# A change to a kernel

A Trainium2 kernel in raw Bass. Each change is traced through the code before it is run; then its result is given, and at the end why.

## The inputs

From the reference program:

~~~python
kernel_name = 'mk_vit_tower_postln_d4_tok_img768_r4_233254'
~~~

The reference program's inputs, by name, type and shape:

~~~text
x: float32 [32, 3, 84, 84]
L0_tok_offset_w: float32 [512, 3, 16, 16]
L0_tok_offset_b: float32 [512]
L0_tok_dconv_w: float32 [192, 3, 16, 16]
L0_tok_bn_gamma: float32 [192]
L0_tok_bn_beta: float32 [192]
L0_attn_Wq: float32 [192, 192]
L0_attn_Wkv: float32 [192, 192]
L0_attn_Wo_ctx: float32 [192, 192]
L0_attn_bo_ctx: float32 [192]
L0_attn_Wo_lat: float32 [192, 192]
L0_attn_bo_lat: float32 [192]
L0_attn_ln_g: float32 [16]
L0_attn_ln_b: float32 [16]
L0_ffn_Wg: float32 [192, 8]
L0_ffn_W1: float32 [8, 192, 1024]
L0_ffn_W2: float32 [8, 512, 192]
L1_attn_Wq: float32 [768, 192]
L1_attn_bq: float32 [768]
L1_attn_Wk: float32 [192, 192]
L1_attn_bk: float32 [192]
L1_attn_Wv: float32 [192, 192]
L1_attn_bv: float32 [192]
L1_attn_A: float32 [16, 16]
L1_attn_id_bias: float32 [48, 16]
L1_attn_sink_scalars: float32 [48, 1, 1]
L1_attn_v_nulls: float32 [4, 192]
L1_attn_Wo: float32 [4, 192, 192]
L1_attn_bo: float32 [4, 192]
L1_ffn_Wg: float32 [8, 192]
L1_ffn_bg: float32 [8]
L1_ffn_Wqkv: float32 [576, 192]
L1_ffn_bqkv: float32 [576]
L1_ffn_Wproj: float32 [192, 192]
L1_ffn_bproj: float32 [192]
L1_ffn_A: float32 [8, 16, 192]
L1_ffn_ba: float32 [8, 16]
L1_ffn_Bm: float32 [8, 576, 16]
L1_ffn_bb: float32 [8, 576]
L2_attn_qkv_w: float32 [576, 192]
L2_attn_proj_w: float32 [192, 192]
L2_attn_proj_b: float32 [192]
L2_ffn_gate_weight: float32 [16, 192]
L2_ffn_Wg: float32 [16, 768, 192]
L2_ffn_Wu: float32 [16, 768, 192]
L2_ffn_Wd: float32 [16, 192, 768]
L2_ffn_Ws_g: float32 [384, 192]
L2_ffn_Ws_u: float32 [384, 192]
L2_ffn_Ws_d: float32 [192, 384]
L3_attn_Wq: float32 [192, 192]
L3_attn_bq: float32 [192]
L3_attn_Wk: float32 [192, 192]
L3_attn_bk: float32 [192]
L3_attn_Wv: float32 [192, 192]
L3_attn_bv: float32 [192]
L3_attn_Wp: float32 [192, 192]
L3_attn_bp: float32 [192]
L3_ffn_W_qkv: float32 [576, 192]
L3_ffn_b_qkv: float32 [576]
L3_ffn_W_gate: float32 [8, 192]
L3_ffn_b_gate: float32 [8]
L3_ffn_A: float32 [8, 16, 192]
L3_ffn_B_lora: float32 [8, 576, 16]
L3_ffn_W_proj: float32 [192, 192]
L3_ffn_b_proj: float32 [192]
~~~

## The kernel

This version passes the check below. Parts that the changes do not touch are left out, as marked.

~~~python
from contextlib import ExitStack, contextmanager
import numpy as np
import concourse.bass as bass
from concourse import mybir
F32 = mybir.dt.float32
U32 = mybir.dt.uint32
TO_INTEGER = 1.5 * 2 ** 23
ALU = mybir.AluOpType
ACT = mybir.ActivationFunctionType
AX_X = mybir.AxisListType.X
IMAGES, TOKENS, DIM = 32, 25, 192
HEADS, HEAD_DIM = 12, 16
QUAD = 32
IMG_PER_TILE = 4
P = QUAD * IMG_PER_TILE
TILES = IMAGES // IMG_PER_TILE
# ... lines 17 to 30 left out
        self.moments = self.sb("moments", [P, TILES, 6])
        self.mean_var = self.sb("mean_var", [P, TILES, 2])
        self.rstd = self.sb("rstd", [P, TILES, 1])
        self.mean = self.mean_var[:, :, 0:1]
        self.identity = self.sb("identity", [P, P])
        self.eps = self.sb("eps", [P, 1])
        self.is_pad = self.sb("is_pad", [P, 1])
        self.minus_half = self.sb("minus_half", [P, 1])
    def sb(self, name, shape):
        return self.scope.enter_context(self.nc.sbuf_tensor(self.prefix + name, shape, F32))
    @contextmanager
    def scratch(self):
        outer = self.scope
        with ExitStack() as self.scope:
            yield
        self.scope = outer
    def keep(self, name, make):
        if name not in self.kept:
            self.kept[name] = make()
        return self.kept[name]
    def sem(self, name):
        s = self.nc.alloc_semaphore(name=self.prefix + name)
        self.sems.append(s)
        return s
    @contextmanager
    def stage(self, name):
        outer, self.sems = self.sems, []
        self.prefix = name
        with self.scratch():
            yield
        self.nc.clear_and_free_semaphores(self.sems)
        self.nc.all_engine_barrier()
        self.prefix, self.sems = "", outer
def setup(tw):
    nc = tw.nc
    zeroed, ready = tw.sem("identity_zeroed"), tw.sem("identity_ready")
    with nc.Block() as block:
        @block.gpsimd
        def _(pool):
            nc.gpsimd.memset(tw.identity[:], 0.0).then_inc(zeroed, 1)
            nc.gpsimd.memset(tw.eps[:], LN_EPS)
            nc.gpsimd.memset(tw.minus_half[:], -0.5)
            pool.wait_ge(zeroed, 1)
            nc.gpsimd.affine_select(out=tw.identity[:], in_=tw.identity[:], compare_op=ALU.not_equal, fill=1.0,
                                    base=0, pattern=[[-1, P]], channel_multiplier=1).then_inc(ready, 1)
            pool.wait_ge(ready, 1)
class TokenNorm:
    def __init__(self, tw, name):
        self.tw = tw
        self.counted, self.aggregated, self.logged, self.rooted = (tw.sem(name + x) for x in ("_norm_counted", "_norm_aggregated", "_norm_logged", "_norm_rooted"))
    def count(self, dve, t):
        tw = self.tw
        tw.nc.vector.bn_stats(tw.moments[:, t, :], tw.y[:, t, :]).then_inc(self.counted, 1)
        if t:
            dve.wait_ge(self.counted, t)
            tw.nc.vector.bn_aggr(tw.mean_var[:, t - 1, :], tw.moments[:, t - 1, :]).then_inc(self.aggregated, 1)
    def end_count(self, dve):
        tw = self.tw
        dve.wait_ge(self.counted, TILES)
        tw.nc.vector.bn_aggr(tw.mean_var[:, TILES - 1, :], tw.moments[:, TILES - 1, :]).then_inc(self.aggregated, 1)
        dve.wait_ge(self.aggregated, TILES)
    def root(self, act):
        tw = self.tw
        tw.nc.scalar.preload_act_table_set("natural_log_exp_and_others")
        act.wait_ge(self.aggregated, TILES)
        tw.nc.scalar.activation(tw.rstd[:], tw.mean_var[:, :, 1:2], ACT.Ln, bias=tw.eps[:]).then_inc(self.logged, 1)
        act.wait_ge(self.logged, 1)
        tw.nc.scalar.activation(tw.rstd[:], tw.rstd[:], ACT.Exp, scale=-0.5).then_inc(self.rooted, 1)
        act.wait_ge(self.rooted, 1)
def rope_attention(tw, name, w, fetch):
    nc = tw.nc
    norm_of = TokenNorm(tw, name)
    PAIRS = TILES // 2
    IMAGES_2 = 2 * IMG_PER_TILE
    PAIR_TOKENS = IMAGES_2 * TOKENS
    WIDE = 4 * (HEAD_DIM + 1)
    CONTEXT = TOKENS + (TOKENS - LATENT)
    KINDS = (slice(0, CONTEXT), slice(CONTEXT, TOKENS))
    FIRST_Q, FIRST_K, LAST = 0, 1, 2
    scale = HEAD_DIM ** -0.5
# ... lines 111 to 116 stand in the diff
    v_in_psum, v_squared, v_summed, v_logged, v_inverse, v_spread, v_ready = (tw.sem(name + x) for x in ("_v_in_psum", "_v_squared", "_v_summed", "_v_logged", "_v_inverse", "_v_spread", "_v_ready"))
    scores_in_psum, masked, row_max, shifted, probs_ready = (tw.sem(name + x) for x in ("_scores_in_psum", "_masked", "_row_max", "_shifted", "_probs"))
    pT_in_psum, pT_ready = tw.sem(name + "_pT_in_psum"), tw.sem(name + "_pT_ready")
    out_in_psum, inv_ready, out_ready = tw.sem(name + "_out_in_psum"), tw.sem(name + "_inv_ready"), tw.sem(name + "_out_ready")
    outT_in_psum, outT_ready = tw.sem(name + "_outT_in_psum"), tw.sem(name + "_outT_ready")
    y_in_psum, y_ready = tw.sem(name + "_y_in_psum"), tw.sem(name + "_y_ready")
    with ExitStack() as ctx:
        def sb(nm, shape):
            return ctx.enter_context(nc.sbuf_tensor(name + nm, shape, F32))
        def pb(nm, shape):
            return ctx.enter_context(nc.psum_tensor(name + nm, shape, F32))
        hT = sb("hT", [P, 2, HALVES, 2, P])
        parts = sb("parts", [P, 2, 3, 2, PAIR_TOKENS])
        kr = sb("kr", [P, 2, 2, IMAGES_2, QUAD])
        qT = sb("qT", [P, 2, 2, IMAGES_2, QUAD])
        kd = sb("kd", [P, 2, 2, IMAGES_2, 4, QUAD])
        v_square = sb("v_square", [P, IMG_PER_TILE * GROUPS * HEAD_DIM])
        v_rstd = sb("v_rstd", [P, 2, IMG_PER_TILE * GROUPS])
        v_rstd_wide = sb("v_rstd_wide", [P, 2, IMG_PER_TILE * GROUPS, 4])
        v_heads = sb("v_heads", [P, 4, IMG_PER_TILE, GROUPS, 4, HEAD_DIM + 1])
        probs = sb("probs", [P, 2, GROUPS, 4, QUAD])
        pT = sb("pT", [P, 2, GROUPS, P])
        top = sb("top", [P, 2, HEADS])
        inv_sum = sb("inv_sum", [P, 2, HEADS])
        out = sb("out", [P, 2, DIM])
        outT = sb("outT", [P, 2, 2, HALVES, IMG_PER_TILE, QUAD])
        bank_v = [pb("bank_v0", [P, 512]), pb("bank_v1", [P, 512])]
        bank_a, bank_b = pb("bank_a", [P, 512]), pb("bank_b", [P, 512])
        bank_s, bank_t, bank_o = pb("bank_s", [P, 2, 512]), pb("bank_t", [P, 512]), pb("bank_o", [P, 512])
        v_cols = IMG_PER_TILE * GROUPS * HEAD_DIM
        ps_v = [bank[:, 0:v_cols].rearrange("p (x d) -> p x d", d=HEAD_DIM) for bank in bank_v]
        ps_hT = bank_a[0:HALF, 0:2 * P]
        group_cols = 4 * TOKENS
        score_at = [(0, 0), (1, 0), (0, group_cols)]
        ps_even = bank_s[:, 0, 0:2 * group_cols].rearrange("p (g a n) -> p g a n", g=2, n=TOKENS)
        ps_odd = bank_s[:, 1:2, 0:group_cols].rearrange("p g (a n) -> p g a n", n=TOKENS)
        ps_o = bank_o[:, 0:GROUPS * WIDE].rearrange("p (h d) -> p h d", d=HEAD_DIM + 1)
        ps_outT = bank_t[0:HALF, 0:HALVES * P]
        ps_y = bank_o[:, 0:DIM]
        ps_bias = bank_o[HALF:HALF + 1, 0:2 * DIM]
        bank_of = {FIRST_K: bank_b, LAST: bank_a, FIRST_Q: bank_b}
        def by_image(x):
            return x.rearrange("p (i n) -> p i n", n=TOKENS)
        block = ctx.enter_context(nc.Block())
        block.sync(fetch)
        @block.tensor
        def _(pe):
            def turn_tokens(t):
                if t:
                    pe.wait_ge(hT_ready, t)
                if t >= 2:
                    pe.wait_ge(turned[LAST], t // 2)
                for k in range(HALVES):
                    mm = nc.tensor.transpose(ps_hT[:, k * P:(k + 1) * P], tw.y[:, t, k * HALF:(k + 1) * HALF], tw.identity[:])
                mm.then_inc(hT_in_psum, 1)
            def project(f, b):
                pe.wait_ge(hT_ready, 2 * f + 2)
                if not f:
                    pe.wait_ge(tokens_cleared, 1)
                if b == FIRST_Q:
                    pe.wait_ge(turned[FIRST_K], f + 1)
                elif f:
                    pe.wait_ge(turned[FIRST_Q if b == FIRST_K else LAST], f)
                for turn in range(2):
                    for k in range(HALVES):
                        tokens = hT[:, f % 2, k].rearrange("q z (j n) -> q (z j) n", n=QUAD)[:, :, 0:TOKENS]
                        mm = nc.tensor.matmul(bank_of[b][:, turn * PAIR_TOKENS:(turn + 1) * PAIR_TOKENS], w["qk"][:, k, b, turn, :], tokens,
                                              start=(k == 0), stop=(k == 1))
                mm.then_inc(in_psum[b], 1)
            def project_values(t):
                f, z = t // 2, t % 2
                pe.wait_ge(k_wide, f + 1)
                pe.wait_ge(k_ready, f + 1)
                if t >= 2:
# ... lines 191 to 201 stand in the diff
                pe.wait_ge(rotated[FIRST_Q], f + 1)
                pe.wait_ge(k_wide, f + 1)
                pe.wait_ge(k_ready, f + 1)
                if t:
                    pe.wait_ge(masked, 2 * t)
                for g in range(GROUPS):
                    rows = slice(half, P) if g == 1 else slice(0, half)
                    bank, at = score_at[g]
                    for j in range(IMG_PER_TILE):
                        mm = nc.tensor.matmul(bank_s[QUAD * j:QUAD * (j + 1), bank, at:at + group_cols], qT[rows, f % 2, g // 2, z * IMG_PER_TILE + j, :],
                                              kd[rows, f % 2, g // 2, z * IMG_PER_TILE + j, :, 0:TOKENS], start=True, stop=True)
                mm.then_inc(scores_in_psum, 1)
            def turn_probs(t):
                pe.wait_ge(probs_ready, t + 1)
                if t >= 2:
                    pe.wait_ge(outT_ready, t - 1)
                for g in range(GROUPS):
                    mm = nc.tensor.transpose(bank_t[:, g * P:(g + 1) * P], probs[:, t % 2, g].rearrange("p a n -> p (a n)"), tw.identity[:])
                mm.then_inc(pT_in_psum, 1)
            def mix_values(t):
                pe.wait_ge(pT_ready, t + 1)
                pe.wait_ge(v_ready, t + 1)
                if t >= 2:
                    pe.wait_ge(y_ready, t - 1)
                elif not t:
                    pe.wait_ge(folded, 2)
                for g in range(GROUPS):
                    for j in range(IMG_PER_TILE):
                        at = slice(QUAD * j, QUAD * (j + 1))
                        mm = nc.tensor.matmul(bank_o[at, g * WIDE:(g + 1) * WIDE], pT[:, t % 2, g, at], v_heads[:, t % 4, j, g, :, :], start=True, stop=True)
                mm.then_inc(out_in_psum, 1)
            def turn_out(t):
                pe.wait_ge(out_ready, t + 1)
                pe.wait_ge(pT_ready, min(t + 2, TILES))
                if t:
                    pe.wait_ge(outT_ready, t)
                for k in range(HALVES):
                    mm = nc.tensor.transpose(ps_outT[:, k * P:(k + 1) * P], out[:, t % 2, k * HALF:(k + 1) * HALF], tw.identity[:])
                mm.then_inc(outT_in_psum, 1)
            def project_out(t):
                pe.wait_ge(outT_ready, t + 1)
                pe.wait_ge(out_ready, min(t + 2, TILES))
                if t:
                    pe.wait_ge(y_ready, t)
                else:
                    pe.wait_ge(scaled_out, 2)
                for c in range(2):
                    for k in range(HALVES):
                        mm = nc.tensor.matmul(ps_y, outT[:, t % 2, c, k].rearrange("q j n -> q (j n)"), w["proj"][:, c, k, :],
                                              start=(c == 0 and k == 0), stop=(c == 1 and k == 1))
                mm.then_inc(y_in_psum, 1)
            turn_tokens(0)
            turn_tokens(1)
            for i in range(-2, TILES + 2):
                f, z = i // 2 + 1, i % 2
                ahead = f < PAIRS
                if 0 <= i < TILES:
                    score(i)
                if 1 <= i <= TILES:
                    turn_probs(i - 1)
                if ahead and z == 0:
                    project(f, FIRST_K)
                    project(f, LAST)
                if 1 <= i <= TILES:
                    mix_values(i - 1)
                if ahead and z == 0:
                    project(f, FIRST_Q)
                if i >= 2:
                    turn_out(i - 2)
                if i == -2:
                    for c in range(2):
                        for k in range(HALVES):
                            mm = nc.tensor.matmul(ps_bias[:, c * DIM:(c + 1) * DIM], w["shift"][:], w["proj"][0:HALF, c, k, :], start=(k == 0), stop=(k == 1))
                    mm.then_inc(folded, 1)
                if f + 1 < PAIRS:
                    turn_tokens(2 * f + 2 + z)
                if 0 <= i + 1 < TILES:
                    project_values(i + 1)
                if i >= 2:
                    project_out(i - 2)
        @block.vector
        def _(dve):
            nc.vector.memset(hT[HALF:P], 0.0).then_inc(tokens_cleared, 1)
            nc.vector.memset(qT[:, :, :, :, TOKENS:QUAD], 0.0)
            nc.vector.memset(kd[:, :, :, :, :, TOKENS:QUAD].rearrange("p z b i a n -> p (z b i a) n"), 0.0).then_inc(ends_cleared, 1)
# ... lines 287 to 315 left out
            def shift(t):
                dve.wait_ge(scores_in_psum, t + 1)
                dve.wait_ge(probs_cleared, 1)
# ... lines 319 to 342 left out
                norm_of.count(dve, t)
            def fold_norm():
                dve.wait_ge(folded, 1)
                bias = w["proj"][HALF:HALF + 1, :, 0, :]
                nc.vector.tensor_tensor(bias, bias, ps_bias.rearrange("q (c n) -> q c n", c=2), ALU.add).then_inc(folded, 1)
                rows = w["proj"][0:HALF].rearrange("q c k n -> q (c k n)")
                nc.vector.tensor_scalar(rows, rows, w["gain"][:], None, ALU.mult).then_inc(scaled_out, 2)
            for i in range(-2, TILES + 2):
                f, z = i // 2 + 1, i % 2
                ahead = f < PAIRS
                if 0 <= i < TILES:
                    sum_values(i)
                    shift(i)
                if ahead and z == 0:
                    turn(f, FIRST_K)
                    turn(f, LAST)
                if 1 <= i <= TILES:
                    divide(i - 1)
                if ahead and z == 0:
                    turn(f, FIRST_Q)
                if 0 <= i < TILES:
                    store_values(i)
                if i == -1:
                    fold_norm()
                if i >= 2:
                    add_residual(i - 2)
            norm_of.end_count(dve)
        @block.scalar
        def _(act):
            def store_tokens(t):
                act.wait_ge(hT_in_psum, t + 1)
                f, z = t // 2, t % 2
                if f >= 2:
                    act.wait_ge(in_psum[FIRST_Q], f - 1)
                nc.scalar.copy(hT[0:HALF, f % 2, :, z, :], ps_hT.rearrange("q (k n) -> q k n", n=P)).then_inc(hT_ready, 1)
            def square_values(t):
                act.wait_ge(v_in_psum, t + 1)
                if t:
                    act.wait_ge(v_summed, t)
                nc.scalar.activation(v_square[:], bank_v[t % 2][:, 0:v_cols], ACT.Square).then_inc(v_squared, 1)
            def invert_values(t):
                act.wait_ge(v_summed, t + 1)
                nc.scalar.activation(v_rstd[:, t % 2, :], v_rstd[:, t % 2, :], ACT.Ln, scale=1.0 / HEAD_DIM, bias=tw.eps[:]).then_inc(v_logged, 1)
                act.wait_ge(v_logged, t + 1)
                nc.scalar.activation(v_rstd[:, t % 2, :], v_rstd[:, t % 2, :], ACT.Exp, scale=-0.5).then_inc(v_inverse, 1)
            def exponent(t):
                act.wait_ge(shifted, t + 1)
                x = probs[:, t % 2, :, :, 0:TOKENS].rearrange("p g a n -> p (g a) n")
                nc.scalar.activation(x, x, ACT.Exp, scale=scale).then_inc(probs_ready, 1)
            def store_probs(t):
                act.wait_ge(pT_in_psum, t + 1)
                if t >= 2:
                    act.wait_ge(out_in_psum, t - 1)
                nc.scalar.copy(pT[:, t % 2].rearrange("p g n -> p (g n)"), bank_t[:, 0:GROUPS * P]).then_inc(pT_ready, 1)
            def store_out(t):
                act.wait_ge(outT_in_psum, t + 1)
                act.wait_ge(ones_ready, 1)
                if t >= 2:
                    act.wait_ge(y_in_psum, t - 1)
                for c, kind in enumerate(KINDS):
                    last = nc.scalar.copy(outT[0:HALF, t % 2, c, :, :, kind], ps_outT.rearrange("q (k j n) -> q k j n", k=HALVES, n=QUAD)[:, :, :, kind])
                last.then_inc(outT_ready, 1)
            nc.scalar.preload_act_table_set("natural_log_exp_and_others")
            store_tokens(0)
            store_tokens(1)
            for i in range(-2, TILES + 2):
                f, z = i // 2 + 1, i % 2
                if 0 <= i < TILES:
                    square_values(i)
                if 1 <= i <= TILES:
                    store_probs(i - 1)
                if 0 <= i < TILES:
                    invert_values(i)
                    exponent(i)
                if i >= 2:
                    store_out(i - 2)
                if f + 1 < PAIRS:
                    store_tokens(2 * f + 2 + z)
            norm_of.root(act)
        @block.gpsimd
# ... lines 423 to 428 stand in the diff
            everything, low, high = slice(0, P), slice(0, half), slice(half, P)
            for f in range(PAIRS):
                pool.wait_ge(turned[FIRST_K], f + 1)
                if f >= 2:
                    pool.wait_ge(scores_in_psum, 2 * f - 2)
                    pool.wait_ge(v_in_psum, 2 * f - 2)
                add(everything, kr, f, FIRST_K).then_inc(rotated[FIRST_K], 1)
                pool.wait_ge(turned[LAST], f + 1)
                pool.wait_ge(rotated[FIRST_K], f + 1)
                add(high, kr, f, LAST).then_inc(rotated[LAST], 1)
                pool.wait_ge(rotated[LAST], f + 1)
                shape = [half, IMAGES_2, 4, TOKENS]
                nc.gpsimd.tensor_tensor(kd[0:half, f % 2, 1, :, :, 0:TOKENS], kr[half:P, f % 2, 1, :, 0:TOKENS].unsqueeze(2).to_broadcast(shape),
                                        w["head_mask"][half:P, :].unsqueeze(1).unsqueeze(3).to_broadcast(shape), ALU.mult).then_inc(k_ready, 1)
                pool.wait_ge(k_ready, f + 1)
                shape = [P, IMAGES_2, 4, TOKENS]
                nc.gpsimd.tensor_tensor(kd[:, f % 2, 0, :, :, 0:TOKENS], kr[:, f % 2, 0, :, 0:TOKENS].unsqueeze(2).to_broadcast(shape),
                                        w["head_mask"][:].unsqueeze(1).unsqueeze(3).to_broadcast(shape), ALU.mult).then_inc(k_wide, 1)
                pool.wait_ge(k_wide, f + 1)
                add(low, qT, f, LAST).then_inc(last_q_rotated, 1)
                pool.wait_ge(last_q_rotated, f + 1)
                pool.wait_ge(turned[FIRST_Q], f + 1)
                add(everything, qT, f, FIRST_Q).then_inc(rotated[FIRST_Q], 1)
                pool.wait_ge(rotated[FIRST_Q], f + 1)
def attention(tw, name, kind, w, given=None):
    nc = tw.nc
    norm_of = TokenNorm(tw, name)
    PAIRS = TILES // 2
    PAIR_TOKENS = 2 * IMG_PER_TILE * TOKENS
    WIDE = 4 * (HEAD_DIM + 1)
    scale = HEAD_DIM ** -0.5
    adapted, unit = kind == "adapted", kind == "unit"
    ROWS = (HALF + 1, w["rows"]) if adapted else (P, P)
    normed, hT_in_psum, hT_ready = tw.sem(name + "_normed"), tw.sem(name + "_hT_in_psum"), tw.sem(name + "_hT_ready")
    ends_cleared = tw.sem(name + "_ends_cleared")
    ones_ready, cleared, centred = tw.sem(name + "_ones"), tw.sem(name + "_cleared"), tw.sem(name + "_centred")
    down_in_psum, mix_ready = tw.sem(name + "_down_in_psum"), tw.sem(name + "_mix_ready")
    a_in_psum, b_in_psum = tw.sem(name + "_a_in_psum"), tw.sem(name + "_b_in_psum")
    squared, sums_in_psum, logged, inverse = (tw.sem(name + x) for x in ("_squared", "_sums_in_psum", "_logged", "_inverse"))
    q_ready, k_first, k_scaled, k_ready, k_wide = (tw.sem(name + x) for x in ("_q_ready", "_k_first", "_k_scaled", "_k_ready", "_k_wide"))
    v_in_psum, v_act, v_dve = tw.sem(name + "_v_in_psum"), tw.sem(name + "_v_act"), tw.sem(name + "_v_dve")
    scores_in_psum, row_max, shifted, probs_ready = (tw.sem(name + x) for x in ("_scores_in_psum", "_row_max", "_shifted", "_probs"))
    pT_in_psum, pT_ready = tw.sem(name + "_pT_in_psum"), tw.sem(name + "_pT_ready")
    out_in_psum, inv_ready, out_ready = tw.sem(name + "_out_in_psum"), tw.sem(name + "_inv_ready"), tw.sem(name + "_out_ready")
    outT_in_psum, outT_ready = tw.sem(name + "_outT_in_psum"), tw.sem(name + "_outT_ready")
    y_in_psum, y_ready = tw.sem(name + "_y_in_psum"), tw.sem(name + "_y_ready")
    with ExitStack() as ctx:
        def sb(nm, shape):
            return ctx.enter_context(nc.sbuf_tensor(name + nm, shape, F32))
        def pb(nm, shape):
            return ctx.enter_context(nc.psum_tensor(name + nm, shape, F32))
        if adapted:
            mixT = sb("mixT", [P, 2, 2 * IMG_PER_TILE, QUAD])
        else:
            h = sb("h", [P, TILES, DIM])
            hT = sb("hT", [P, 2, HALVES, 2, P])
        if unit:
            mean = sb("w_mean", [HALF, HALVES * 2 * HEADS])
            square = sb("square", [P, 2, 3, PAIR_TOKENS])
            inv_std = sb("inv_std", [P, 2, 3, PAIR_TOKENS])
            k_unit = sb("k_unit", [P, 2, 2, PAIR_TOKENS])
        qT = sb("qT", [P, 2, 2, 2 * IMG_PER_TILE, QUAD])
        kd = sb("kd", [P, 2, 2, 2 * IMG_PER_TILE, 4, TOKENS])
        v_heads = sb("v_heads", [P, 4, IMG_PER_TILE, GROUPS, 4, HEAD_DIM + 1])
        probs = sb("probs", [P, 2, GROUPS, 4, QUAD])
        pT = sb("pT", [P, 2, GROUPS, P])
        top = sb("top", [P, 2, HEADS])
        inv_sum = sb("inv_sum", [P, 2, HEADS])
        out = sb("out", [P, 2, DIM])
        outT = sb("outT", [P, 2, HALVES, P])
        bank_h, bank_a, bank_b = pb("bank_h", [P, 512]), pb("bank_a", [P, 512]), pb("bank_b", [P, 512])
        bank_s, bank_t, bank_o = pb("bank_s", [P, GROUPS, 512]), pb("bank_t", [P, 512]), pb("bank_o", [P, 512])
        ps_v = bank_h[:, 0:IMG_PER_TILE * GROUPS * (HEAD_DIM + 1)].rearrange("p (x d) -> p x d", d=HEAD_DIM + 1)
        ps_s = bank_s[:, :, 0:4 * TOKENS].rearrange("p g (a n) -> p g a n", n=TOKENS)
        ps_o = bank_o[:, 0:GROUPS * WIDE].rearrange("p (h d) -> p h d", d=HEAD_DIM + 1)
        ps_outT = bank_t[0:HALF, 0:HALVES * P]
        ps_y = bank_o[:, 0:DIM]
        half = P // 2
        ps_q = (bank_a[:, 0:PAIR_TOKENS], bank_a[0:half, PAIR_TOKENS:2 * PAIR_TOKENS])
        ps_k = (bank_b[:, 0:PAIR_TOKENS], bank_a[half:P, PAIR_TOKENS:2 * PAIR_TOKENS])
# ... lines 509 to 521 left out
        def _(pe):
# ... lines 523 to 586 left out
            def score(t):
# ... lines 588 to 594 left out
                for g in range(GROUPS):
                    rows = slice(half, P) if g == 1 else slice(0, half)
                    for j in range(IMG_PER_TILE):
                        mm = nc.tensor.matmul(bank_s[QUAD * j:QUAD * (j + 1), g, 0:4 * TOKENS], qT[rows, f % 2, g // 2, z * IMG_PER_TILE + j, :],
                                              kd[rows, f % 2, g // 2, z * IMG_PER_TILE + j, :, :], start=True, stop=True)
# ... lines 600 to 659 left out
        def _(dve):
# ... lines 661 to 686 left out
            def diagonal(rows, f, c, src):
                shape = [rows.stop - rows.start, 2 * IMG_PER_TILE, 4, TOKENS]
                return nc.vector.tensor_tensor(kd[0:shape[0], f % 2, c], by_image(src).unsqueeze(2).to_broadcast(shape),
# ... lines 690 to 708 left out
            def store_values(t):
# ... lines 710 to 713 left out
                for a in (2, 3):
                    rows = slice(QUAD * a, QUAD * a + TOKENS)
                    last = nc.vector.tensor_copy(v_heads[rows, t % 4, :, :, a, :].rearrange("p j g d -> p (j g) d"), ps_v[rows])
                last.then_inc(v_dve, 1)
# ... lines 718 to 763 left out
        def _(act):
# ... lines 765 to 797 left out
            def store_values(t):
# ... lines 799 to 802 left out
                for a in (0, 1):
                    rows = slice(QUAD * a, QUAD * a + TOKENS)
                    last = nc.scalar.copy(v_heads[rows, t % 4, :, :, a, :].rearrange("p j g d -> p (j g) d"), ps_v[rows])
                last.then_inc(v_act, 1)
# ... lines 807 to 843 left out
        def _(pool):
# ... lines 845 to 851 left out
            def store_keys(f):
# ... lines 853 to 856 left out
                nc.gpsimd.tensor_tensor(kd[:, f % 2, 0], by_image(k_unit[:, f % 2, 0]).unsqueeze(2).to_broadcast(shape),
# ... lines 858 to 863 left out
class BranchQueries:
# ... lines 865 to 868 left out
        self.tw, self.w = tw, w
# ... lines 870 to 897 left out
    def copy(self, act, banks):
        act.wait_ge(self.cleared, 1)
        for gp in range(self.PREP):
            act.wait_ge(self.in_psum, gp + 1)
            for k in range(HALVES):
# ... lines 903 to 905 left out
                last = self.tw.nc.scalar.copy(dst, src.unsqueeze(2).to_broadcast([rows, 8, 2, HEAD_DIM]))
            last.then_inc(self.copied, 1)
# ... lines 908 to 927 left out
def branch_attention(tw, name, w, queries):
# ... lines 929 to 950 left out
    with ExitStack() as ctx:
# ... lines 952 to 1117 left out
        def _(dve):
# ... lines 1119 to 1160 left out
            def store_values(t):
# ... lines 1162 to 1165 left out
                for a in (2, 3):
                    rows = slice(QUAD * a, QUAD * a + TOKENS)
                    last = nc.vector.tensor_copy(v_heads[rows, t % 4, :, :, a, :].rearrange("p j g d -> p (j g) d"), ps_v[rows])
                last.then_inc(v_dve, 1)
# ... lines 1170 to 1237 left out
        def _(act):
# ... lines 1239 to 1244 left out
            def store_values(t):
# ... lines 1246 to 1249 left out
                for a in (0, 1):
                    rows = slice(QUAD * a, QUAD * a + TOKENS)
                    last = nc.scalar.copy(v_heads[rows, t % 4, :, :, a, :].rearrange("p j g d -> p (j g) d"), ps_v[rows])
                last.then_inc(v_act, 1)
# ... lines 1254 to 1265 left out
            def store_out(t):
# ... lines 1267 to 1270 left out
                for i in range(2):
                    last = nc.scalar.copy(outT[0:HALF, t % 2, :, :, 2 * i:2 * i + 2, 0:TOKENS].rearrange("q k c j n -> q (k c) j n"),
                                          bank_o[0:HALF, i, 0:4 * QUERIES].rearrange("q (x j n) -> q x j n", j=2, n=TOKENS))
                last.then_inc(outT_ready, 1)
# ... lines 1275 to 1318 left out
GRID = 5
# ... lines 1320 to 1461 left out
def sample(tw, k, w):
# ... lines 1463 to 1471 left out
    with tw.scratch():
# ... lines 1473 to 1479 left out
        with nc.psum_tensor("ps_rows", [P, 2, KHALVES, 512], F32) as ps, nc.psum_tensor("ps_places", [P, 2, 2 * 512], F32) as ps_places:
# ... lines 1481 to 1509 left out
            with nc.Block() as block:
# ... lines 1511 to 1605 left out
                def _(pool):
# ... lines 1607 to 1610 left out
                    for i, ho, t, p in steps:
# ... lines 1612 to 1614 left out
                        for h in range(KHALVES):
                            own = k.rel_x[:, h, i * STEP_TOKENS:(i + 1) * STEP_TOKENS].rearrange("q (g j) -> q g j", j=IMG_PER_TILE)
                            last = nc.gpsimd.tensor_tensor(hat_x[:, p, h * GRID * IMG_PER_TILE:(h + 1) * GRID * IMG_PER_TILE, :].rearrange("q (g j) x -> q g j x", j=IMG_PER_TILE),
                                                           own.unsqueeze(3).to_broadcast(shape), w["column"][:].unsqueeze(1).unsqueeze(1).to_broadcast(shape), ALU.subtract)
                        last.then_inc(s["hat_x_sub"], 1)
# ... lines 1620 to 1623 left out
                    def far_step(i, q, t, p, wy, wx):
# ... lines 1625 to 1633 left out
                        for h in range(KHALVES):
                            last = nc.gpsimd.tensor_tensor(hat_x[:, p, h * GRID * IMG_PER_TILE:(h + 1) * GRID * IMG_PER_TILE, :].rearrange("q (g j) x -> q g j x", j=IMG_PER_TILE),
                                                           own(k.rel_x[:, h]).unsqueeze(3).to_broadcast(shape), w["cover_x"][:, wx, :].unsqueeze(1).unsqueeze(1).to_broadcast(shape), ALU.subtract)
                        last.then_inc(f["hat_x_sub"], 1)
# ... lines 1638 to 1799 left out
def front(tw, m, name, wg, experts, pair=True, fetch=None):
# ... lines 1801 to 1843 left out
class TokenBuffers:
    def __init__(self, tw):
        self.h = tw.sb("h_all", [P, TILES, DIM])
        self.hT = tw.sb("hT_all", [HALF + 8, HALVES, TILES, P])
        self.logits = tw.sb("logits", [P, TILES, 16])
        self.step, self.steps = tw.sem("routing_step"), 0
class PairBuffers(TokenBuffers):
    def __init__(self, tw):
        super().__init__(tw)
        sb = tw.sb
        self.score = sb("score", [P, TILES, 8])
        self.rest = sb("rest", [P, TILES, 8])
        self.cand = sb("cand", [P, TILES, 8])
        self.best = sb("best", [P, 2, TILES, 1])
        self.first = sb("first", [P, TILES, 1])
        self.total = sb("total", [P, TILES, 1])
        self.chosen = sb("chosen", [P, TILES, 2, 8])
        self.countdown = sb("countdown", [P, 8])
        self.const = tw.sem("countdown_ready")
class MoeBuffers(PairBuffers):
    def __init__(self, tw):
        super().__init__(tw)
        self.combine = tw.sb("combine", [P, TILES, 8])
        self.spread = tw.sb("spread", [P, TILES, P])
class Chain:
    def __init__(self, eng, m):
        self.eng, self.m = eng, m
    def __call__(self, ins):
        ins.then_inc(self.m.step, 1)
        self.m.steps += 1
        self.eng.wait_ge(self.m.step, self.m.steps)
def pick_two(nc, m, after, scores):
    shape = [P, TILES, 8]
    for k in range(2):
        x = scores if k == 0 else m.rest
        after(nc.vector.tensor_reduce(m.best[:, k], x[:, :, 0:8], AX_X, ALU.max))
        after(nc.vector.tensor_tensor(m.cand[:], x[:, :, 0:8], m.best[:, k].to_broadcast(shape), ALU.is_equal))
        after(nc.vector.tensor_tensor(m.cand[:], m.cand[:], m.countdown[:].unsqueeze(1).to_broadcast(shape), ALU.mult))
        after(nc.vector.tensor_reduce(m.first[:], m.cand[:], AX_X, ALU.max))
        after(nc.vector.tensor_tensor(m.chosen[:, :, k, :], m.cand[:], m.first[:].to_broadcast(shape), ALU.is_equal))
        if k == 0:
            after(nc.vector.scalar_tensor_tensor(out=m.rest[:], in0=m.chosen[:, :, 0, :], scalar=-1e30,
                                                 in1=x[:, :, 0:8], op0=ALU.mult, op1=ALU.add))
def lora_gate(tw, m, name, bg):
    nc = tw.nc
    shape = [P, TILES, 8]
    shifted, exped = tw.sem(name + "_gate_shifted"), tw.sem(name + "_gate_exped")
    with nc.Block() as block:
        @block.vector
        def _(dve):
            after = Chain(dve, m)
            after(nc.vector.tensor_tensor(m.logits[:, :, 0:8], m.logits[:, :, 0:8], bg[:].unsqueeze(1).to_broadcast(shape), ALU.add))
            after(nc.vector.tensor_reduce(m.first[:], m.logits[:, :, 0:8], AX_X, ALU.max))
            nc.vector.tensor_tensor(m.score[:], m.logits[:, :, 0:8], m.first[:].to_broadcast(shape), ALU.subtract).then_inc(shifted, 1)
            dve.wait_ge(exped, 1)
            after(nc.vector.tensor_reduce(m.total[:], m.score[:], AX_X, ALU.add))
            after(nc.vector.reciprocal(m.total[:], m.total[:]))
            after(nc.vector.tensor_tensor(m.score[:], m.score[:], m.total[:].to_broadcast(shape), ALU.mult))
            pick_two(nc, m, after, m.score)
            after(nc.vector.tensor_tensor(m.cand[:], m.chosen[:, :, 0, :], m.chosen[:, :, 1, :], ALU.add))
            after(nc.vector.scalar_tensor_tensor(out=m.combine[:], in0=m.cand[:], scalar=2.0, in1=m.score[:],
                                                 op0=ALU.mult, op1=ALU.mult))
        @block.scalar
        def _(act):
            act.wait_ge(shifted, 1)
            nc.scalar.activation(m.score[:], m.score[:], ACT.Exp).then_inc(exped, 1)
def spread_gate(tw, m, name, biased):
    nc = tw.nc
    expanded, turned = tw.sem(name + "_expanded"), tw.sem(name + "_turned")
    RANK = P // 8
    with nc.sbuf_tensor(name + "_wide", [P, TILES, 8, RANK], F32) as wide, nc.psum_tensor(name + "_ps_spread", [P, 2, 512], F32) as ps, \
            nc.psum_tensor(name + "_ps_rows", [8, 2, 512], F32) as ps_rows, nc.Block() as block:
        @block.vector
        def _(dve):
            nc.vector.tensor_copy(wide[:], m.combine[:].unsqueeze(3).to_broadcast([P, TILES, 8, RANK])).then_inc(expanded, 1)
            nc.vector.memset(m.hT[HALF:HALF + 1, 0], 1.0)
            dve.wait_ge(turned, 1)
            nc.vector.tensor_copy(m.spread[:, 0:4, :].rearrange("p t n -> p (t n)"), ps[:, 0, :])
        @block.tensor
        def _(pe):
# ... lines 1924 to 1930 stand in the diff
        def _(act):
            act.wait_ge(turned, 1)
            nc.scalar.copy(m.spread[:, 4:8, :].rearrange("p t n -> p (t n)"), ps[:, 1, :])
            if biased:
                nc.scalar.copy(m.hT[HALF:HALF + 8, 1].rearrange("q t n -> q (t n)"), ps_rows[:].rearrange("q b n -> q (b n)"))
class PairLists:
    def __init__(self, tw, capacity):
        nc = tw.nc
        scope = tw.scope.enter_context
        dram = lambda nm, shape: nc.dram_tensor(tw.prefix + nm, shape, F32, kind="Internal").ap()
        self.h_rows, self.first_rows, self.second_rows = (dram(nm, (TILES * P, DIM)) for nm in ("h_rows", "first_rows", "second_rows"))
        self.ranks = dram("ranks", (16, IMAGES * TOKENS))
        self.index = scope(nc.sbuf_tensor(tw.prefix + "pair_index", [capacity, 8, 2], U32))
        self.slot = tw.sb("pair_slot", [P, 1])
        self.zeros = tw.sb("pair_zeros", [P, DIM])
        self.x = tw.sb("pair_x", [P, 8, 2, DIM])
        self.chosen_rows, self.ones, self.rank = (tw.sb("pair_" + nm, [16, IMAGES * TOKENS]) for nm in ("chosen_rows", "ones", "rank"))
        self.h_saved, self.cleared, self.constants, self.rank_saved = (tw.sem("pair_" + nm) for nm in ("h_saved", "cleared", "constants", "rank_saved"))
def choose_pair(tw, m, name, lists):
    nc = tw.nc
    shifted, exped = tw.sem(name + "_pair_shifted"), tw.sem(name + "_pair_exped")
    turned, picked, ranked = tw.sem(name + "_turned"), tw.sem(name + "_picked"), tw.sem(name + "_ranked")
    weighed = tw.sem(name + "_weighed")
    with nc.psum_tensor(name + "ps_rows", [P, 2, 512], F32) as ps, nc.Block() as block:
        @block.sync
        def _(sp):
            sp.dma_start(lists.h_rows.rearrange("(t p) n -> p t n", p=P), m.h[:]).then_inc(lists.h_saved, 16)
            sp.wait_ge(lists.constants, 1)
            for rows in (lists.first_rows, lists.second_rows):
                sp.dma_start(rows.rearrange("(t p) n -> p t n", p=P), lists.zeros[:].unsqueeze(1).to_broadcast([P, TILES, DIM])).then_inc(lists.cleared, 16)
            sp.wait_ge(ranked, 1)
            sp.dma_start(lists.ranks, lists.rank[:]).then_inc(lists.rank_saved, 16)
        @block.gpsimd
        def _(pool):
            nc.gpsimd.memset(lists.zeros[:], 0.0).then_inc(lists.constants, 1)
            nc.gpsimd.memset(lists.ones[:], 1.0).then_inc(lists.constants, 1)
            nc.gpsimd.memset(lists.x[:], 0.0).then_inc(lists.constants, 1)
            nc.gpsimd.iota(lists.slot[:], [[0, 1]], base=0, channel_multiplier=1, allow_small_or_imprecise_dtypes=True).then_inc(lists.constants, 1)
        @block.vector
        def _(dve):
            after = Chain(dve, m)
            pick_two(nc, m, after, m.logits)
            nc.vector.tensor_tensor(m.first[:], m.best[:, 1], m.best[:, 0], ALU.subtract).then_inc(shifted, 1)
            dve.wait_ge(turned, 1)
            dve.wait_ge(lists.constants, 4)
            for c in range(2):
                half = slice(IMAGES // 2 * TOKENS * c, IMAGES // 2 * TOKENS * (c + 1))
                after(nc.vector.tensor_copy(lists.chosen_rows[:, half].rearrange("r (i n) -> r i n", n=TOKENS),
                                            ps[0:16, c, 0:4 * P].rearrange("r (i n) -> r i n", n=QUAD)[:, :, 0:TOKENS]))
            nc.vector.tensor_tensor_scan(lists.rank[:], lists.ones[:], lists.chosen_rows[:], 0.0, ALU.mult, ALU.add).then_inc(ranked, 1)
            dve.wait_ge(exped, 1)
            after(nc.vector.tensor_scalar(m.total[:], m.first[:], 1.0, None, ALU.add))
            after(nc.vector.reciprocal(m.total[:], m.total[:]))
            nc.vector.tensor_tensor(m.first[:], m.first[:], m.total[:], ALU.mult).then_inc(weighed, 1)
            dve.wait_ge(weighed, 1)
        @block.scalar
        def _(act):
            act.wait_ge(shifted, 1)
            nc.scalar.activation(m.first[:], m.first[:], ACT.Exp).then_inc(exped, 1)
        @block.tensor
        def _(pe):
            pe.wait_ge(shifted, 1)
            for t in range(TILES):
                mm = nc.tensor.transpose(ps[0:16, t // 4, (t % 4) * P:(t % 4 + 1) * P], m.chosen[:, t, :, :], tw.identity[:])
            mm.then_inc(turned, 1)
def experts_by_pair(tw, m, name, lists, weights, capacity, queries):
    nc = tw.nc
    norm_of = TokenNorm(tw, name)
    n_exp, hidden = weights.w_in.shape[0], weights.hidden
    ft = hidden // P
    fb, C, RING, AHEAD, NB = ft // 2, capacity, 3, 4, len(weights.win)
    names = "counted listed x_in_psum xT_ready up_in_psum silu gated down_in_psum down_ready first_added added".split()
    s = {k: tw.sem(name + "_" + k) for k in names}
    gathered = [tw.sem(f"{name}_gathered{e}") for e in range(n_exp)]
    ranks_loaded = [tw.sem(f"{name}_ranks_loaded{b}") for b in range(2)]
    scattered = [tw.sem(f"{name}_scattered{b}") for b in range(RING)]
    y_loaded = [tw.sem(f"{name}_y_loaded{c}") for c in range(4)]
    step = tw.sem(name + "_step")
    with ExitStack() as ctx:
        def sb(nm, shape):
# ... lines 2011 to 2480 left out
def build(nc, ins, out):
    with ExitStack() as ctx:
        tw = Tower(nc, ctx, ins)
# ... lines 2484 to 2546 left out
        rope = {"qk": weight("w_L0_attn_qk", ins["L0_attn_qk"], [P, HALVES, 3, 2, P], pending),
                "proj": weight("w_L0_attn_proj", ins["L0_attn_proj"], [P, 2, HALVES, DIM], pending),
                "cos_sin": weight("w_rope_cos_sin", ins["rope_cos_sin"], [P, 2, TOKENS], pending), "centre": weight("w_rope_centre", ins["rope_centre"], [P, 2 * HEAD_DIM], pending),
# ... lines 2550 to 2594 left out
        def stage_7(tw):
            attention(tw, "L3_attn", "biased", w7)
# ... lines 2597 to 2631 left out
def layout(x):
# ... lines 2633 to 2656 left out
    at = lambda i, size: slice(MARGIN + size * i, MARGIN + size * (i + 1))
# ... lines 2658 to 2687 left out
    centre = np.zeros((2, 4, HEAD_DIM, 2, HEAD_DIM), np.float32)
    for g in range(2):
        centre[g, :, :, g] = np.eye(HEAD_DIM) - 1.0 / HEAD_DIM
    o["rope_centre"] = centre.reshape(P, 2 * HEAD_DIM)
# ... lines 2692 to 2706 left out
    def value_slots(x, last):
        x = x[..., 2 * DIM:].reshape(-1, GROUPS, 4, HEAD_DIM).transpose(0, 2, 1, 3)
        return np.concatenate([x, np.full(x.shape[:3] + (1,), last, x.dtype)], 3).reshape(len(x), -1)
# ... lines 2710 to 2731 left out
        at = slice(TOKENS, TOKENS + BRANCHES)
# ... lines 2733 to 2737 left out
    half = HEAD_DIM // 2
# ... lines 2739 to 2793 left out
~~~

## The check

Each version is built for the chip and then run in the instruction-level simulator with its race detector on. The run must end, and the outputs must be finite and agree with the reference within bounds. A version can fail by a data race, a semaphore race, a deadlock, NaN or inf, wrong values, a read of memory that it has not written, or a refusal by the build. The simulator fills memory that was never written with NaN and refuses most reads of bytes that still belong to an earlier tile.

## Change 1, to the kernel above

~~~diff
--- before.py
+++ after.py
@@ -111,6 +111,7 @@
     half = P // 2
     folded, scaled_out, ones_ready = tw.sem(name + "_folded"), tw.sem(name + "_scaled_out"), tw.sem(name + "_ones")
     tokens_cleared, ends_cleared, probs_cleared, out_cleared = (tw.sem(name + x) for x in ("_tokens_cleared", "_ends_cleared", "_probs_cleared", "_out_cleared"))
+    rest_cleared = tw.sem(name + "_rest_cleared")
     hT_in_psum, hT_ready = tw.sem(name + "_hT_in_psum"), tw.sem(name + "_hT_ready")
     in_psum, turned, rotated = ([tw.sem(f"{name}_{x}{b}") for b in range(3)] for x in ("in_psum", "turned", "rotated"))
     last_q_rotated, k_wide, k_ready = tw.sem(name + "_last_q_rotated"), tw.sem(name + "_k_wide"), tw.sem(name + "_k_ready")
@@ -191,11 +192,12 @@
                     pe.wait_ge(v_ready, t - 1)
                 else:
                     pe.wait_ge(ends_cleared, 1)
+                    pe.wait_ge(rest_cleared, 1)
                 for j in range(IMG_PER_TILE):
                     first, last = (kd[:, f % 2, block, z * IMG_PER_TILE + j].rearrange("q a n -> q (a n)") for block in range(2))
                     to = ps_v[t % 2][:, GROUPS * j:GROUPS * (j + 1), :].rearrange("n g d -> n (g d)")
                     nc.tensor.matmul(to[:, 0:2 * HEAD_DIM], first, w["centre"][:, 0:2 * HEAD_DIM], start=True, stop=True)
-                    mm = nc.tensor.matmul(to[:, 2 * HEAD_DIM:], last[0:half], w["centre"][0:half, 0:HEAD_DIM], start=True, stop=True)
+                    mm = nc.tensor.matmul(to[:, 2 * HEAD_DIM:], last, w["centre"][:, 0:HEAD_DIM], start=True, stop=True)
                 mm.then_inc(v_in_psum, 1)
             def score(t):
                 f, z = t // 2, t % 2
@@ -423,6 +425,11 @@
         def _(pool):
             nc.gpsimd.memset(outT[:], 0.0).then_inc(out_cleared, 1)
             nc.gpsimd.memset(probs[:, :, :, :, TOKENS:QUAD].rearrange("p z g a n -> p (z g a) n"), 0.0).then_inc(probs_cleared, 1)
+            pool.wait_ge(probs_cleared, 1)
+            for z in range(2):
+                last = nc.gpsimd.memset(kd[half:P, z, 1, :, :, 0:TOKENS].rearrange("p i a n -> p (i a) n"), 0.0)
+            last.then_inc(rest_cleared, 1)
+            pool.wait_ge(rest_cleared, 1)
             def add(rows, to, f, b):
                 p = parts[rows, f % 2, b]
                 return nc.gpsimd.tensor_tensor(to[rows, f % 2, b // 2, :, 0:TOKENS], by_image(p[:, 0, :]), by_image(p[:, 1, :]), ALU.add)
@@ -1924,7 +1931,8 @@
             pe.wait_ge(expanded, 1)
             for t in range(TILES):
                 mm = nc.tensor.transpose(ps[:, t // 4, t % 4 * P:(t % 4 + 1) * P], wide[:, t].rearrange("p e r -> p (e r)"), tw.identity[:])
-                if biased:
+            if biased:
+                for t in range(TILES):
                     mm = nc.tensor.transpose(ps_rows[:, t // 4, t % 4 * P:(t % 4 + 1) * P], m.combine[:, t, :], tw.identity[:])
             mm.then_inc(turned, 1)
         @block.scalar
~~~

### Trace

1. Hunks in order.
- A semaphore `rest_cleared` is created.
- `project_values` gains `pe.wait_ge(rest_cleared, 1)` in its t < 2 branch. Its second matmul now takes all of `last` and `w["centre"][:, 0:HEAD_DIM]` instead of rows 0:half.
- Pool gains a wait on `probs_cleared`, two memsets of `kd[half:P, z, 1, :, :, 0:TOKENS]`, an increment of `rest_cleared` and a wait on it.
- `spread_gate` runs its eight `ps_rows` transposes after the eight `ps` transposes instead of interleaving them.

2. Shapes of the widened matmul. P = 128 and half = 64. `kd` is [128, 2, 2, 8, 4, 32], so `last` is [128, 4·32 = 128]. The moving operand is [128, 16], and the output `to[:, 32:48]` is [128, 16] in `bank_v`. Both operands are fp32 in SBUF and start at partition 0. The contraction is now 128 rows, the same as in the neighbouring `first` matmul, and the output fits one bank.

3. Which bytes are newly read? They are `kd[64:128, f%2, 1, z*4+j, :, 0:32]`. Columns 25:32 come from the DVE memset of `kd[:, :, :, :, :, TOKENS:QUAD]`, which covers every partition, both buffers and both blocks and increments `ends_cleared`. Columns 0:25 come from the Pool loop: z = 0 and z = 1, block 1, eight images, four slots. Together 25 + 7 = 32 columns are written, so no NaN byte is left in either buffer.

4. Does anything overwrite those zeros? The printed Pool loop writes `kd[0:half, f % 2, 1, ...]` and `kd[:, f % 2, 0, ...]`. Neither touches rows 64:128 of block 1. Trips f = 0 and 1 fill both buffers, and f = 3 reuses buffer 1 with the same row ranges. Lines 287 to 315 are not printed, so no DVE write there can be checked. The zeros hold for all eight tiles as far as the printed lines show.

5. Would the added rows change the product? `centre[g, :, :, g]` fills rows 0:64 only in columns 0:16 and rows 64:128 only in columns 16:32. For columns 0:16, rows 64:128 are stored zeros from `np.zeros`. `w["centre"]` has shape [P, 32], and the first matmul already read it whole. The extra terms are 0·0, finite on both sides, so the values stand.

6. Ordering of the new write against PE. At t = 0 (i = -1) PE takes `k_wide` ≥ 1, `k_ready` ≥ 1, `ends_cleared` ≥ 1 and `rest_cleared` ≥ 1. At t = 1 it takes the same clearing waits. At t = 2..7 the other branch omits them, but PE executed them earlier in its own stream, and the value stays at 1 until the stage ends.

7. Only the z = 1 memset increments. Could z = 0 still be running on a Q7 core? Each core reaches z = 1 only after its own share of z = 0, and the Trainium skill's GPSIMD page says completion needs all eight cores' writes drained. The increment therefore covers both memsets. Both start at partition 64, so each core keeps its own partitions, and they write disjoint bytes, so neither needs a wait on the other.

8. Can the memsets collide with other accesses? The DVE ends memset uses columns 25:32 and Pool uses 0:25, so they are disjoint. `score` with g = 1 reads rows 64:128 of block g//2 = 0, and with g = 2 reads rows 0:64 of block 1. Neither reads the cleared area. Later Pool writes follow `pool.wait_ge(rest_cleared, 1)`.

9. Does the added Pool wait close a cycle? `probs_cleared` is incremented by the Pool memset just before it, and `rest_cleared` by Pool's own memset. Neither depends on another engine. Each has one increment with a threshold of 1, so no other increment can satisfy the wait. `tw.sem` registers the new name, and the stage clears it after the block.

10. Legality of the memset: `[64, 8, 4, 25]` merges i and a since 128 = 4·32, giving [64, 32, 25] in SBUF from partition 64. Pool touches no PSUM.

11. PSUM in `project_values`: each output region gets one `start=True, stop=True` matmul, so clearing bank bits loses nothing. Both matmuls into `bank_v` now span the same 128 rows, which leaves no pair of different row tiles there.

12. `spread_gate`: with `biased`, `mm` ends as the `ps_rows` transpose at t = 7; otherwise it is the `ps` one. MATMULs complete in program order, so `turned` covers all 16 transposes or all 8. Slices are t//4 = 0, 1 and t%4·128, each written once. DVE and ACT both wait for `turned`. `m.combine` is only read, and its writes passed `after` in the earlier block.

13. Weighing: no fault is found in the printed lines. The riskiest access is the full-height read of `last`, closed by the Pool memsets behind `pe.wait_ge(rest_cleared, 1)` plus `ends_cleared`. The forecast is that the version passes.

Verdict before the run: it passes the check (chance of passing: 95 in 100).

### Result

The version passed the check. It also gave the right result on a Trainium2 chip.

## Why change 1 passed

A near version failed with a data race:

~~~text
RaceCondition: Serialization hazard (Pool instruction with Q7 core 0 writing SBUF partitions 64-79 then Pool instruction with Q7 core 4 writing SBUF partitions 64-79): the earlier instruction is Pool instruction #139 and engine Pool is only synchronized with Pool instructions through #137 when the current instruction issues; two Q7 cores both reading, or both writing, the same 16 SBUF partitions at the same time can corrupt data and hang the Pool engine (seen on trn2 hardware). Make the Pool engine wait for the earlier instruction's completion before it issues the current one.
Earlier instruction:
[cut]
~~~

From that version to this one:

~~~diff
--- before.py
+++ after.py
@@ -430,4 +430,5 @@
                 last = nc.gpsimd.memset(kd[half:P, z, 1, :, :, 0:TOKENS].rearrange("p i a n -> p (i a) n"), 0.0)
             last.then_inc(rest_cleared, 1)
+            pool.wait_ge(rest_cleared, 1)
             def add(rows, to, f, b):
                 p = parts[rows, f % 2, b]
~~~

The easiest place to break was Pool's queue around the new memsets of `kd[half:P, z, 1, :, :, 0:TOKENS]`. Q7 cores count from an operand's start partition, so in these memsets core 0 writes partitions 64-79. In an operand starting at 0, core 4 writes them. The message gives the deciding rule: Pool must wait for completion between two such instructions. The skill's warning that consecutive Pool instructions are no barrier between cores agrees.

The near version lacked only `pool.wait_ge(rest_cleared, 1)`. The message has core 0, then core 4, both writing 64-79, with Pool synchronized through #137 and #139 outstanding. Its printed part names no buffers; #139 is likely the z = 1 memset, and the later instruction `add(everything, kr, f, FIRST_K)` at f = 0. The intervening `pool.wait_ge(turned[FIRST_K], f + 1)` does not wait on that memset. Different bytes do not help, because the hazard is two cores on the same 16 partitions. The added wait closes it.

At the front, `pool.wait_ge(probs_cleared, 1)` separates the start-0 memset of `probs` from the first start-64 memset; removing it is not run. The two `kd` memsets share start 64, hence one core map. The values hold because every newly read column of `last` is cleared, behind `ends_cleared` and `rest_cleared`.

The trace in hindsight. The forecast was right. Step 8 cited the deciding line, "Later Pool writes follow `pool.wait_ge(rest_cleared, 1)`", but tested only which bytes overlap. It never asked which Q7 core serves partitions 64-79 under start 64 and under start 0, so the hazard shown by the near version was closed without being named. Step 7 looked at cores only between the two `kd` memsets. The `probs` memset followed by the z = 0 memset was not examined for cores; step 9 treated that wait only as a possible deadlock. Step 4 rests partly on left-out DVE lines, and step 12's "earlier block" on left-out callers. The pass settles both doubts for the simulated run.

To carry over. When a Pool instruction starting at partition 64 is added beside Pool instructions starting at 0, check for a completion wait on both sides, even if the buffers differ, since different Q7 cores then serve the same 16 partitions.
